# A change to a kernel

A Trainium2 kernel in raw Bass. Each change is traced through the code before it is run; then its result is given, and at the end why.

## The inputs

From the reference program:

~~~python
kernel_name = 'mk_audio_tower_d1_tok_audfeat512_r4_d92cd5'
~~~

The reference program's inputs, by name, type and shape:

~~~text
x: float32 [16, 750, 128]
L0_tok_W1: float32 [128, 512]
L0_tok_b1: float32 [512]
L0_tok_W2: float32 [512, 512]
L0_tok_b2: float32 [512]
L0_tok_W3: float32 [512, 1]
L0_tok_b3: float32 [1]
L0_attn_gamma: float32 [128]
L0_attn_beta: float32 [128]
L0_attn_wq1: float32 [512, 128]
L0_attn_wqd: float32 [512, 3]
L0_attn_wk1: float32 [512, 128]
L0_attn_wkd: float32 [512, 3]
L0_attn_wv1: float32 [512, 128]
L0_attn_wvd: float32 [512, 3]
L0_attn_wout: float32 [128, 512]
L0_ffn_gate_w: float32 [128, 16]
L0_ffn_w1: float32 [16, 128, 512]
L0_ffn_b1: float32 [16, 512]
L0_ffn_w2: float32 [16, 512, 128]
L0_ffn_b2: float32 [16, 128]
L0_ffn_sw1: float32 [128, 512]
L0_ffn_sb1: float32 [512]
L0_ffn_sw2: float32 [512, 128]
L0_ffn_sb2: float32 [128]
~~~

## The kernel

This version passes the check below. Parts that the changes do not touch are left out, as marked.

~~~python
import concourse.bass as bass
from concourse import mybir
from contextlib import ExitStack
F32 = mybir.dt.float32
I32 = mybir.dt.int32
U32 = mybir.dt.uint32
BF16 = mybir.dt.bfloat16
ALU = mybir.AluOpType
ACT = mybir.ActivationFunctionType
AX_X = mybir.AxisListType.X
B, T, C = 16, 750, 128
N = T // 2
PT_ = 125
TT_, NT = T // PT_, N // PT_
# ... lines 15 to 17 left out
E = 16
TOK = B * N
CAP = TOK // E
ROW = C + E
# ... lines 22 to 25 left out
def wait(eng, sem, value):
    if isinstance(value, int) and value <= 0:
        return
    eng.wait_ge(sem, value)
# ... lines 30 to 37 left out
def build(nc, x, tW1, tb1, tW2, tb2, tW3, tb3, gamma, beta, wq1, wqd, wk1, wkd, wv1, wvd, wout,
          gate_w, ew1, eb1, ew2, eb2, sw1, sb1, sw2, sb2, out):
    ctx = ExitStack()
    with ctx:
        ctx.enter_context(nc.allow_non_contiguous_dma(reason="short vectors, once"))
        def sb(name, shape, dt=F32):
            return ctx.enter_context(nc.sbuf_tensor(name, shape, dt))
        mid = ctx.enter_context(ExitStack())
        def sbm(name, shape, dt=F32):
            return mid.enter_context(nc.sbuf_tensor(name, shape, dt))
        def sem(name):
            return ctx.enter_context(nc.semaphore(name))
        z_dram = nc.dram_tensor("z_scratch", (B, DC, T), F32, kind="Internal").ap()
        table = nc.dram_tensor("token_table", (TOK, ROW), F32, kind="Internal").ap()
        probs_dram = nc.dram_tensor("probs_scratch", (B, E, N), F32, kind="Internal").ap()
        table_b = table.rearrange("(b n) c -> b n c", n=N)
        bank = [ctx.enter_context(nc.psum_tensor(f"bank{i}", [128, 512], F32)) for i in range(8)]
        ident = sb("ident", [128, 128])
# ... lines 56 to 60 left out
        idx = sb("idx", [PT_, E, NT], U32)
# ... lines 62 to 64 left out
        before = sb("before", [128, 128])
# ... lines 66 to 73 left out
        sb2b = sbm("sb2b", [PT_, C])
# ... lines 75 to 78 left out
        Hall = sbm("Hall", [PT_, B, NT, C])
        tTall = sbm("tTall", [128, TOK])
        out_rows = out.rearrange("b n c -> (b n) c")
        with ExitStack() as one:
            def sb_(name, shape, dt=F32):
                return one.enter_context(nc.sbuf_tensor(name, shape, dt))
            def sem(name):
                return one.enter_context(nc.semaphore(name))
# ... lines 87 to 102 left out
            X = sb_("X", [PT_, 2, TT_, C])
# ... lines 104 to 107 left out
            s_w = sem("s_tok_weights")
# ... lines 109 to 132 left out
            def _(sp):
                sp.dma_start(X[:, 0], x[0].rearrange("(k p) c -> p k c", p=PT_)).then_inc(s_x[0], 16)
                sp.dma_start(W1[:], tW1).then_inc(s_w, 16)
                sp.dma_start(b1c[:], tb1.rearrange("(m p) -> p m", p=128)).then_inc(s_w, 16)
                sp.dma_start(W2[:], tW2.rearrange("(k p) n -> p k n", p=128)).then_inc(s_w, 16)
                sp.dma_start(b2c[:], tb2.rearrange("(m p) -> p m", p=128)).then_inc(s_w, 16)
                sp.dma_start(w3c[:], tW3.rearrange("(m p) o -> p (m o)", p=128)).then_inc(s_w, 16)
                sp.dma_start(b3c[:], tb3.rearrange("(o n) -> o n", o=1).broadcast_to([B, 1])).then_inc(s_w, 16)
# ... lines 141 to 152 left out
                sp.dma_start(sb2b[:], sb2.rearrange("(o n) -> o n", o=1).broadcast_to([PT_, C])).then_inc(s_w2, 16)
                sp.dma_start(X[:, 1], x[1].rearrange("(k p) c -> p k c", p=PT_)).then_inc(s_x[1], 16)
                with sp.Fori(0, B // 2) as i:
# ... lines 156 to 170 left out
            def _(pool):
                nc.gpsimd.memset(ident[:], 0.0).then_inc(s_pool, 1)
                pool.wait_ge(s_pool, 1)
                nc.gpsimd.affine_select(out=ident[:], in_=ident[:], compare_op=ALU.not_equal, fill=1.0, base=0,
# ... lines 175 to 186 left out
                for h, slope in enumerate(slopes(HEADS)):
                    nc.gpsimd.tensor_scalar(nbias[:, h], dist[:], slope, None, ALU.mult).then_inc(s_pool, 1)
# ... lines 189 to 192 left out
                nc.gpsimd.tensor_scalar(qkd[:, 0], qkd[:, 0], -(DH ** -0.5), None, ALU.mult).then_inc(s_prep, 1)
                for a in range(3):
                    for m in range(DC):
                        nc.gpsimd.tensor_scalar(wvtap[:, a, m], wraw[:, 2, m], vd[:, m, a:a + 1], None,
                                                ALU.mult).then_inc(s_prep, 1)
# ... lines 198 to 201 left out
            def _(pe):
                def layer1(g, p):
                    pe.wait_ge(s_xt, g + 1)
                    for m in range(DC):
                        wait(pe, s_g1, 4 * g + m - 1)
                        nc.tensor.matmul(bank[2 + m % 2][:, :N], W1[:, m * 128:(m + 1) * 128], xT[:, p],
                                         start=True, stop=True).then_inc(s_h1, 1)
                def layer2(g, p, ms):
                    pe.wait_ge(s_g1, 4 * g + 4)
                    for m in ms:
                        wait(pe, s_g2, 4 * g + m - 1)
                        for k in range(DC):
                            last = nc.tensor.matmul(bank[4 + m % 2][:, :N], W2[:, k, m * 128:(m + 1) * 128],
                                                    h1[:, p, k], start=(k == 0), stop=(k == DC - 1))
                        last.then_inc(s_h2, 1)
                def layer3(g, p):
                    pe.wait_ge(s_g2, 4 * g + 4)
                    wait(pe, s_zc, g - 1)
                    for c in range(DC):
                        last = nc.tensor.matmul(bank[6 + p][32 * c:32 * c + 32, :N], w3rep[:, c], h2[:, p, c],
# ... lines 222 to 224 left out
                pe.wait_ge(s_w, 16 * TOK_W)
                pe.wait_ge(s_w3, 1)
                pe.wait_ge(s_x[0], 16)
                for k in range(3):
                    last = nc.tensor.transpose(bank[0][:, k * PT_:(k + 1) * PT_], X[:, 0, k], ident[:PT_, :PT_])
                last.then_inc(s_xp, 1)
                layer1(0, 0)
                def two_batches(i):
                    for s in range(4):
# ... lines 234 to 238 left out
                        for k in range(3):
                            last = nc.tensor.transpose(bank[1 - p][:, k * PT_:(k + 1) * PT_],
                                                       X[:, nxt // 2, 3 * (nxt % 2) + k], ident[:PT_, :PT_])
# ... lines 242 to 247 left out
                with pe.Fori(1, B // 2) as i:
# ... lines 249 to 252 left out
                for n, (src, _) in enumerate(jobs):
                    wait(pe, s_wc, n - 3)
                    nc.tensor.transpose(bank[n % 4][:, 0:128], src, ident[:]).then_inc(s_wt, 1)
                pe.wait_ge(s_zsum, 8)
                for n in range(2):
                    for k in range(TT_):
                        col = (n * TT_ + k) * B
                        last = nc.tensor.transpose(bank[4][:PT_, col:col + B],
                                                   cs[:, 1 - n + k * PT_:1 - n + (k + 1) * PT_], ident[:B, :B])
                last.then_inc(s_cp, 1)
            @block.scalar
            def _(act):
                def gelu1(g, p):
                    for m in range(DC):
# ... lines 267 to 269 left out
                        nc.scalar.activation(h1[:, p, m], bank[2 + m % 2][:, :N], ACT.Gelu,
                                             bias=b1c[:, m:m + 1]).then_inc(s_g1, 1)
                def gelu2(g, p, ms):
                    for m in ms:
# ... lines 274 to 276 left out
                        nc.scalar.activation(h2[:, p, m], bank[4 + m % 2][:, :N], ACT.Gelu,
                                             bias=b2c[:, m:m + 1]).then_inc(s_g2, 1)
                act.wait_ge(s_w, 16 * TOK_W)
# ... lines 280 to 287 left out
                with act.Fori(1, B // 2) as i:
# ... lines 289 to 292 left out
            def _(dve):
                def copy_x(g, p):
                    dve.wait_ge(s_xp, g + 1)
                    wait(dve, s_h1, 4 * g - 4)
                    nc.vector.tensor_copy(xT[:, p], bank[p][:, :N]).then_inc(s_xt, 1)
                dve.wait_ge(s_w, 16 * TOK_W)
                nc.vector.tensor_copy(w3rep[:], w3c[:, :, None].broadcast_to([128, DC, 32])).then_inc(s_w3, 1)
                copy_x(0, 0)
                with dve.Fori(0, B // 2) as i:
                    for s in range(4):
# ... lines 303 to 309 left out
                        nc.vector.tensor_copy(zsb[:, p], bank[6 + p][:, :N]).then_inc(s_zc, 1)
                for n, (_, dst) in enumerate(jobs):
                    dve.wait_ge(s_wt, n + 1)
                    nc.vector.tensor_copy(dst, bank[n % 4][:, 0:128]).then_inc(s_wc, 1)
                dve.wait_ge(s_zl, 16)
                for c in range(1, DC):
                    nc.vector.tensor_tensor(zrow[:, 0], zrow[:, 0], zrow[:, c], ALU.add).then_inc(s_zsum, 1)
                    dve.wait_ge(s_zsum, c)
                dve.wait_ge(s_sig, 1)
                nc.vector.tensor_scalar(imp[:], imp[:], TEMP, None, ALU.add).then_inc(s_zsum, 1)
# ... lines 320 to 324 left out
                nc.vector.tensor_scalar(imp[:], imp[:], isum[:, 1:2], float(N), ALU.mult, ALU.mult).then_inc(s_zsum, 1)
                dve.wait_ge(s_zsum, 7)
                dve.wait_ge(s_pool, 8)
                nc.vector.tensor_tensor_scan(cs[:, 1:T + 1], ones_t[:], imp[:], 0.0, ALU.mult,
                                             ALU.add).then_inc(s_zsum, 1)
                dve.wait_ge(s_cp, 1)
                nc.vector.tensor_copy(csT[:].rearrange("p k b -> p (k b)"), bank[4][:PT_, :2 * TT_ * B])
        with ExitStack() as two:
            def sb_(name, shape, dt=F32):
                return two.enter_context(nc.sbuf_tensor(name, shape, dt))
            def sem(name):
                return two.enter_context(nc.semaphore(name))
# ... lines 337 to 342 left out
            X2 = sb_("X2", [PT_, 2, TT_, C])
# ... lines 344 to 355 left out
            n1 = sb_("n1", [PT_, NT, C])
            n2 = sb_("n2", [PT_, NT, C])
# ... lines 358 to 368 left out
            row = sb_("row", [PT_, NT, ROW])
# ... lines 370 to 375 left out
            bS, bT, bO = (bank[0], bank[1]), (bank[2], bank[3]), bank[4]
            G0, G1, G2 = bank[5], bank[6], bank[7]
# ... lines 378 to 399 left out
            s_tp = sem("s_probs_transposed_in_psum")
# ... lines 401 to 423 left out
            def bodies(eng, body):
                for b in range(FIRST, LOOP0):
                    body(b, b % 2)
                with eng.Fori(LOOP0, LOOP1 - 1, 2) as i:
# ... lines 428 to 432 left out
            def _(sp):
                def body(b, u):
# ... lines 435 to 446 left out
                    if valid(m):
                        sp.wait_ge(s_tt, m + 1)
                        sp.dma_start(tTall[:, bass.ds(m * N, N)], tT[:]).then_inc(s_tts, 16)
# ... lines 450 to 459 left out
            def _(pe):
# ... lines 461 to 471 left out
                def transpose_probs(b, h):
# ... lines 473 to 475 left out
                    for i in range(NT):
                        last = nc.tensor.transpose(bT[0][:PT_, i * PT_:(i + 1) * PT_],
                                                   P[:, h % 4, SEG[ORDER.index(i)]:SEG[ORDER.index(i)] + PT_],
                                                   ident[:PT_, :PT_])
                    last.then_inc(s_tp, 1)
                    wait(pe, s_pt1, n)
                    for at, (i, j) in enumerate(((1, 1), (2, 1), (2, 2))):
                        f = SEG[ORDER.index(i)] + j * PT_
                        last = nc.tensor.transpose(bT[1][:PT_, at * PT_:(at + 1) * PT_], P[:, h % 4, f:f + PT_],
                                                   ident[:PT_, :PT_])
                    last.then_inc(s_tp, 1)
# ... lines 487 to 518 left out
                def pool_tokens(m, u):
# ... lines 520 to 523 left out
                    for t in range(NT):
                        for k in range(TT_):
                            last = nc.tensor.matmul(G2[:PT_, t * C:(t + 1) * C], Wt[:, k, t * PT_:(t + 1) * PT_],
                                                    X2[:, u, k], start=(k == 0), stop=(k == TT_ - 1))
                    last.then_inc(s_ein, 1)
                def transpose_tokens(src, done):
                    for t in range(NT):
                        last = nc.tensor.transpose(G2[:, t * PT_:(t + 1) * PT_], src[:, t, 0:C], ident[:PT_, :PT_])
                    last.then_inc(done, 1)
                def body(b, u):
                    v_ = 1 - u
                    for h in range(HEADS):
# ... lines 536 to 549 left out
                        if h == 1 and valid(b - 2):
# ... lines 551 to 553 left out
                            for t in range(NT):
                                last = nc.tensor.transpose(G1[:E, t * PT_:(t + 1) * PT_], row[:, t, C:ROW],
                                                           ident[:PT_, :PT_])
# ... lines 557 to 561 left out
                        if h == 3 and valid(b - 1):
# ... lines 563 to 565 left out
                            for t in range(NT):
                                for c in range(DC):
                                    last = nc.tensor.matmul(G2[:PT_, t * C:(t + 1) * C],
# ... lines 569 to 592 left out
            def _(act):
                def body(b, u):
                    for h in range(HEADS):
# ... lines 596 to 604 left out
                        if valid(m):
                            n, hh = 8 * m + (h - 2) % 8, (h - 2) % 4
                            act.wait_ge(s_tp, 2 * n + 2)
# ... lines 608 to 650 left out
            def _(pool):
                nc.gpsimd.memset(xnT[:, :, 0:2], 0.0).then_inc(s_pad, 1)
                def rsqrt(ve, r, mv, sem_, n, dve_sem, dve_n):
                    wait_apart(pool, dve_sem, dve_n, s_on[1])
                    nc.gpsimd.tensor_scalar(ve[:], mv[:, :, 1], EPS, None, ALU.add).then_inc(sem_, 1)
# ... lines 656 to 670 left out
            def _(dve):
# ... lines 672 to 677 left out
                def ln_apply(dst, src, mv, r, s):
                    for t in range(NT):
                        nc.vector.tensor_scalar(dst[:, t, 0:C], src(t), mv[:, t, 0:1], r[:, t:t + 1],
                                                ALU.subtract, ALU.mult).then_inc(s, 1)
                def body(b, u):
                    for h in range(HEADS):
                        m = b if h else b - 1
                        if valid(m):
# ... lines 686 to 689 left out
                            for q, i in enumerate(ORDER):
                                w = (i + 1) * PT_
                                nc.vector.tensor_scalar(P[:, hh, SEG[q]:SEG[q] + w], P[:, hh, SEG[q]:SEG[q] + w],
                                                        prec[:, hh, q:q + 1], None, ALU.mult).then_inc(s_pn, 1)
                        if valid(b):
                            n = 8 * b + h
                            wait(dve, s_tp, 2 * (n - 3))
                            for q, i in enumerate(ORDER):
# ... lines 698 to 700 left out
                                nc.vector.tensor_tensor_reduce(
                                    out=P[:, h % 4, SEG[q]:SEG[q] + w], in0=bS[min(q, 1)][:PT_, at:at + w],
                                    in1=nbias[:, h, (2 - i) * PT_:N], scale=1.0, scalar=MASKED, op0=ALU.add,
                                    op1=ALU.min, accum_out=nmax[:, h % 4, q:q + 1]).then_inc(s_s, 1)
                        m = b if h >= 2 else b - 1
                        if valid(m):
                            n, hh = 8 * m + (h - 2) % 8, (h - 2) % 4
                            dve.wait_ge(s_tp, 2 * n + 1)
                            wait(dve, s_pv, 4 * m + ((h - 2) % 8) // 2 - 1)
                            nc.vector.tensor_copy(PT[:, hh, 0:N], bT[0][:PT_, :N]).then_inc(s_pt0, 1)
                        if h == 0 and valid(b - 2):
# ... lines 712 to 717 left out
                            nc.vector.tensor_tensor(row[:, :, C:ROW], lg[:],
                                                    lrec[:, :, None].broadcast_to([PT_, NT, E]),
                                                    ALU.mult).then_inc(s_lf, 1)
                        m, c = (b, 3) if h == 0 else (b + 1, h // 2 - 1)
                        if h % 2 == 0 and valid(m):
                            for q in range(2):
# ... lines 724 to 726 left out
                                nc.vector.scalar_tensor_tensor(out=tap1[:, q], in0=ps[:, 1:N + 1],
                                                               scalar=qkd[:, q, c, 1:2], in1=tap0[:, q],
                                                               op0=ALU.mult, op1=ALU.add).then_inc(s_t1, 1)
                                dve.wait_ge(s_t1, n + 1)
                                wait(dve, s_sp, 16 * (m - 1) + 4 * c + 4)
                                nc.vector.scalar_tensor_tensor(out=QK[:, q, c], in0=ps[:, 2:N + 2],
                                                               scalar=qkd[:, q, c, 2:3], in1=tap1[:, q],
                                                               op0=ALU.mult, op1=ALU.add).then_inc(s_qk, 1)
                        if h == 1 and valid(b + 2):
                            m, base = b + 2, (2 * LN + 1) * (b + 2)
                            dve.wait_ge(s_ein, m + 1)
                            nc.vector.tensor_copy(Hall[:, m], G2[:PT_, :NT * C].rearrange("p (t c) -> p t c", c=C)
# ... lines 739 to 761 left out
                        if h == 3 and valid(b - 1):
                            m, base = b - 1, (LN + 1) * (b - 1)
                            dve.wait_ge(s_wo, m + 1)
                            nc.vector.tensor_tensor(Hall[:, m], Hall[:, m],
                                                    G2[:PT_, :NT * C].rearrange("p (t c) -> p t c", c=C),
                                                    ALU.add).then_inc(s_g, 1)
# ... lines 768 to 797 left out
        with ExitStack() as three:
            def sb_(name, shape, dt=F32):
                return three.enter_context(nc.sbuf_tensor(name, shape, dt))
            def sem(name):
                return three.enter_context(nc.semaphore(name))
            TOPBIT = 29
            hS = sb_("hS", [128, 2, DC, N])
            oS = sb_("oS", [PT_, 2, NT, C])
# ... lines 806 to 813 left out
            s_hr = sem("s_shared_h_ready")
# ... lines 815 to 822 left out
            def _(pool):
# ... lines 824 to 828 left out
            def _(sp):
                with sp.Fori(0, B // 2) as i:
# ... lines 831 to 837 left out
            def _(pe):
                def total(n):
                    pe.wait_ge(s_n, n + 1)
                    nc.tensor.matmul(bank[4][:, 0:1], same[:], cnt[:, 0:1], start=True, stop=True).then_inc(s_tot, 1)
                pe.wait_ge(s_i, 2)
                with pe.Fori(0, B // 2) as i:
                    for u in range(2):
                        b = 2 * i + u
                        for m in range(DC):
                            if m >= 2:
                                pe.wait_ge(s_hr, 4 * b + m - 1)
                            elif u == 1:
                                pe.wait_ge(s_hr, 8 * i + 4)
                            else:
                                pe.wait_ge(s_hr, 8 * i)
                            nc.tensor.matmul(bank[m % 2][:, :N], SW1[:, m * 128:(m + 1) * 128],
                                             tTall[:, bass.ds(b * N, N)], start=True, stop=True).then_inc(s_h, 1)
                        total(2 * b)
                        pe.wait_ge(s_hr, 4 * b + 4)
                        pe.wait_ge(s_yr, 2 * b)
                        for t in range(NT):
                            for k in range(DC):
                                last = nc.tensor.matmul(bank[2 + u][:PT_, t * C:(t + 1) * C],
# ... lines 861 to 865 left out
            def _(act):
                with act.Fori(0, B // 2) as i:
                    for u in range(2):
                        b = 2 * i + u
                        for m in range(DC):
# ... lines 871 to 873 left out
                            nc.scalar.activation(hS[:, u, m], bank[m % 2][:, :N], ACT.Gelu_apprx_tanh,
                                                 bias=sb1c[:, m:m + 1]).then_inc(s_hr, 1)
            @block.vector
            def _(dve):
                def count(n):
                    nc.vector.tensor_scalar(flags[:], probsT[:], cand[:, 0:1].bitcast(F32), 0.0, ALU.is_ge, ALU.add,
                                            accum_out=cnt[:, 0:1]).then_inc(s_n, 1)
                def decide(n, k):
                    dve.wait_ge(s_tot, n + 1)
                    nc.vector.scalar_tensor_tensor(out=grow[:], in0=bank[4][:, 0:1], scalar=float(CAP),
                                                   in1=step[:, k:k + 1], op0=ALU.is_ge, op1=ALU.mult).then_inc(s_thr, 1)
# ... lines 885 to 904 left out
                with dve.Fori(0, B // 2) as i:
                    for u in range(2):
# ... lines 907 to 910 left out
                        nc.vector.tensor_tensor(oS[:, u], bank[2 + u][:PT_, :NT * C].rearrange(
                            "p (t c) -> p t c", c=C), Hall[:, b], ALU.add).then_inc(s_yr, 1)
                        dve.wait_ge(s_yr, 2 * b + 1)
                        nc.vector.tensor_tensor(oS[:, u], oS[:, u], sb2b[:, None, :].broadcast_to([PT_, NT, C]),
                                                ALU.add).then_inc(s_yr, 1)
                        decide(2 * b + 1, 1)
        mid.close()
        with ExitStack() as lst:
            def sb_(name, shape, dt=F32):
                return lst.enter_context(nc.sbuf_tensor(name, shape, dt))
            def sem(name):
                return lst.enter_context(nc.semaphore(name))
# ... lines 923 to 964 left out
            def _(pool):
# ... lines 966 to 973 left out
            def _(sp):
# ... lines 975 to 987 left out
            def _(pe):
                pe.wait_ge(s_sel, 2)
                nc.tensor.matmul(bank[5][:, 0:1], same[:], cnt[:, 1:2], start=True, stop=True)
                nc.tensor.matmul(bank[5][:, 1:2], before[:], cnt[:, 2:3], start=True, stop=True).then_inc(s_m, 1)
                pe.wait_ge(s_sel, 8)
                nc.tensor.matmul(bank[6][:, 0:1], before[:], place[:, 2 * N - 1:2 * N], start=True,
                                 stop=True).then_inc(s_m, 1)
                pe.wait_ge(s_sel, 9)
                for j in range(TILES):
                    last = nc.tensor.transpose(bank[j // 3][:PT_, (j % 3) * 128:(j % 3 + 1) * 128],
                                               chosen[:, j * PT_:(j + 1) * PT_], ident[:])
                last.then_inc(s_m, 1)
                pe.wait_ge(s_hot, HOT)
                pe.wait_ge(s_c, 5)
                def collect(n, first, final):
                    for g in range(E // GE):
                        c0 = n * E + g * GE
                        last = nc.tensor.matmul(bank[g][:, 0:SLOT * GE],
                                                hotA2[:, bass.ds(c0 * 2 * AW, GE * 2 * AW)],
                                                hotB[:, :, bass.ds(c0, GE)], start=first, stop=final)
                    return last
                hotA2 = hotA[:].rearrange("p c v a -> p (c v a)")
                collect(0, True, False)
                with pe.Fori(1, TILES * PAIRS - 1) as n:
                    collect(n, False, False)
                collect(TILES * PAIRS - 1, False, True).then_inc(s_m, 1)
                pe.wait_ge(s_hot, HOT_LISTS + 1)
                nc.tensor.transpose(bank[5][:PT_, :E * NT], idxf[:], ident[:E * NT, :E * NT]).then_inc(s_m, 1)
            @block.vector
            def _(dve):
                dve.wait_ge(s_c, 4)
                nc.vector.tensor_scalar(over[:], probsT[:], thr[:, 0:1].bitcast(F32), 0.0, ALU.is_gt, ALU.add,
                                        accum_out=cnt[:, 1:2]).then_inc(s_sel, 1)
                nc.vector.tensor_scalar(tied[:], probsT[:], thr[:, 0:1].bitcast(F32), 0.0, ALU.is_equal, ALU.add,
                                        accum_out=cnt[:, 2:3]).then_inc(s_sel, 1)
                dve.wait_ge(s_sel, 2)
                nc.vector.tensor_tensor_scan(ties[:], ones_r[:], tied[:], 0.0, ALU.mult, ALU.add).then_inc(s_sel, 1)
                dve.wait_ge(s_m, 1)
                nc.vector.tensor_scalar(room[:, 0:1], bank[5][:, 0:1], -1.0, float(CAP), ALU.mult,
                                        ALU.add).then_inc(s_sel, 1)
                dve.wait_ge(s_sel, 4)
                nc.vector.tensor_tensor(room[:, 1:2], room[:, 0:1], bank[5][:, 1:2], ALU.subtract).then_inc(s_sel, 1)
                dve.wait_ge(s_sel, 5)
                nc.vector.scalar_tensor_tensor(out=ties[:], in0=ties[:], scalar=room[:, 1:2], in1=tied[:],
                                               op0=ALU.is_le, op1=ALU.mult).then_inc(s_sel, 1)
                dve.wait_ge(s_sel, 6)
                nc.vector.tensor_tensor(chosen[:], over[:], ties[:], ALU.add).then_inc(s_sel, 1)
                dve.wait_ge(s_sel, 7)
                nc.vector.tensor_tensor_scan(place[:], ones_r[:], chosen[:], 0.0, ALU.mult, ALU.add).then_inc(s_sel, 1)
                dve.wait_ge(s_sel, 8)
                dve.wait_ge(s_m, 2)
                nc.vector.scalar_tensor_tensor(out=chosen[:], in0=place[:], scalar=bank[6][:, 0:1], in1=chosen[:],
                                               op0=ALU.add, op1=ALU.mult).then_inc(s_sel, 1)
                dve.wait_ge(s_m, 3)
                for n in range(2):
                    nc.vector.tensor_scalar(slot[:, n * 384:(n + 1) * 384], bank[n][:PT_, :384], -1.0, None,
                                            ALU.add).then_inc(s_hot, 1)
                dve.wait_ge(s_hot, 2)
                nc.vector.tensor_scalar(slot_a[:], slot[:], 5, None, ALU.arith_shift_right).then_inc(s_hot, 1)
                nc.vector.tensor_scalar(slot_b[:], slot[:], SLOT - 1, None, ALU.bitwise_and).then_inc(s_hot, 1)
                dve.wait_ge(s_hot, 4)
                nc.vector.tensor_copy(fa[:], slot_a[:]).then_inc(s_hot, 1)
                nc.vector.tensor_copy(fb[:], slot_b[:]).then_inc(s_hot, 1)
                nc.vector.tensor_copy(tcol[:].rearrange("p (j s e) -> p j s e", j=TILES, e=E),
                                      tidx[:].rearrange("p s j -> p j s")[:, :, :, None].broadcast_to(
                                          [PT_, TILES, PAIRS, E])).then_inc(s_hot, 1)
                dve.wait_ge(s_hot, 7)
                for a in range(NA):
                    nc.vector.tensor_scalar(hotA[:, :, 0, a], fa[:], float(a), pidx[:, 0:1], ALU.is_equal,
                                            ALU.mult).then_inc(s_hot, 1)
                    nc.vector.scalar_tensor_tensor(out=hotA[:, :, 1, a], in0=fa[:], scalar=float(a), in1=tcol[:],
                                                   op0=ALU.is_equal, op1=ALU.mult).then_inc(s_hot, 1)
                for s in range(SLOT):
                    nc.vector.tensor_scalar(hotB[:, s], fb[:], float(s), None, ALU.is_equal).then_inc(s_hot, 1)
                nc.vector.tensor_scalar(diagi[:], diagi[:], 5, None, ALU.arith_shift_right).then_inc(s_i, 1)
                dve.wait_ge(s_i, 1)
                nc.vector.tensor_scalar(diag[:], diagi[:], 0.0, None, ALU.is_equal).then_inc(s_i, 1)
                dve.wait_ge(s_i, 2)
                dve.wait_ge(s_m, 4)
                for g in range(E // GE):
                    nc.vector.tensor_tensor(picked[:, g], bank[g][:, :SLOT * GE].rearrange("p (b e) -> p b e", e=GE),
                                            diag[:, None, :].broadcast_to([128, SLOT, GE]),
                                            ALU.mult).then_inc(s_hot, 1)
                dve.wait_ge(s_hot, HOT_LISTS - 1)
                nc.vector.reduce_sum(lists[:].rearrange("p g b -> p (g b)"),
                                     picked[:].rearrange("p g b e -> p (g b) e"), AX_X).then_inc(s_hot, 1)
                dve.wait_ge(s_ll, 16 * 2 * E)
                nc.vector.scalar_tensor_tensor(out=idxf[:], in0=listp[:, 1], scalar=float(PT_), in1=listp[:, 0],
                                               op0=ALU.mult, op1=ALU.add).then_inc(s_hot, 1)
                dve.wait_ge(s_m, 5)
                nc.vector.tensor_copy(idx[:].rearrange("p e k -> p (e k)"), bank[5][:PT_, :E * NT])
        with ExitStack() as four:
            def sb_(name, shape, dt=F32):
# ... lines 1081 to 1105 stand in the diff
            @block.sync
            def _(sp):
                def load(e, u):
                    sp.dma_start(EW1[:, u], ew1[e]).then_inc(s_w[u], 16)
                    sp.dma_start(EW2[:, u], ew2[e].rearrange("(k p) n -> p k n", p=128)).then_inc(s_w[u], 16)
                    sp.dma_start(EB1[:, u], eb1[e].rearrange("(m p) -> p m", p=128)).then_inc(s_w[u], 16)
                    sp.dma_start(EB2[:, u], eb2[e].rearrange("(o n) -> o n", o=1).broadcast_to([PT_, C])
                                 ).then_inc(s_w[u], 16)
                for u in range(2):
# ... lines 1115 to 1166 stand in the diff
                                                        hE[:, u, k, t * PT_:(t + 1) * PT_], EW2[:, u, k],
                                                        start=(k == 0), stop=(k == DC - 1))
# ... lines 1169 to 1203 stand in the diff
_INS = ['x', 'L0_tok_W1', 'L0_tok_b1', 'L0_tok_W2', 'L0_tok_b2', 'L0_tok_W3', 'L0_tok_b3', 'L0_attn_gamma',
        'L0_attn_beta', 'L0_attn_wq1', 'L0_attn_wqd', 'L0_attn_wk1', 'L0_attn_wkd', 'L0_attn_wv1', 'L0_attn_wvd',
        'L0_attn_wout', 'L0_ffn_gate_w', 'L0_ffn_w1', 'L0_ffn_b1', 'L0_ffn_w2', 'L0_ffn_b2', 'L0_ffn_sw1',
        'L0_ffn_sb1', 'L0_ffn_sw2', 'L0_ffn_sb2']
_OUTS = [((B, N, C), 'float32')]
def kernel(**inputs):
    import numpy as _np
    import concourse.bacc as _bacc
    from concourse import mybir as _mybir
    from concourse.bass_utils import run_bass_kernel_spmd as _run
    nc = _bacc.Bacc("TRN2", target_bir_lowering=False, num_devices=1)
    arrays, args = {}, []
    for name in _INS:
        a = _np.ascontiguousarray(inputs[name])
        arrays[f"in_{name}_dram"] = a
        args.append(nc.dram_tensor(f"in_{name}_dram", a.shape, _mybir.dt.from_np(a.dtype), kind="ExternalInput").ap())
    for i, (shape, dtype) in enumerate(_OUTS):
        dt = _mybir.dt.from_np(_np.dtype(dtype))
        args.append(nc.dram_tensor(f"out_{i}_dram", shape, dt, kind="ExternalOutput").ap())
    build(nc, *args)
    r = _run(nc, [arrays], core_ids=[0])
    got = tuple(r.results[0][f"out_{i}_dram"] for i in range(len(_OUTS)))
    return got[0]
~~~

## The check

Each version is built for the chip and then run in the instruction-level simulator with its race detector on. The run must end, and the outputs must be finite and agree with the reference within bounds. A version can fail by a data race, a semaphore race, a deadlock, NaN or inf, wrong values, a read of memory that it has not written, or a refusal by the build. The simulator fills memory that was never written with NaN and refuses most reads of bytes that still belong to an earlier tile. The race detector takes semaphore waits and drains, with what follows from them, as order. Queue order serves between TensorE's matmuls and transposes, except in the row-tile case below; on another engine it does not order a compute instruction's write after an earlier compute instruction's read, whatever the distance. It also counts as data races, when nothing orders them, two engines on one PSUM bank and 32-partition quadrant, reads included; two matmuls from different row tiles of one tiling mode into one bank and quadrant; and two Pool instructions in which different Q7 cores both read or both write the same 16 partitions, the cores being counted from each operand's start partition. A wait on an engine's compute instruction covers its earlier compute instructions. Most reads of SBUF or PSUM bytes last written under another tensor's name are refused, padding included.

## Change 1, to the kernel above

~~~diff
--- before.py
+++ after.py
@@ -1081,25 +1081,28 @@
                 return four.enter_context(nc.sbuf_tensor(name, shape, dt))
             def sem(name):
                 return four.enter_context(nc.semaphore(name))
+            RING = 4
             EW1 = sb_("EW1", [128, 2, D])
             EW2 = sb_("EW2", [128, 2, DC, C])
             EB1 = sb_("EB1", [128, 2, DC])
             EB2 = sb_("EB2", [PT_, 2, C])
-            ids = [[sb_(f"ids{u}{k}", [PT_, 1], U32) for k in range(NT)] for u in range(2)]
-            tok = sb_("tok", [PT_, 2, NT, ROW])
+            ids = [[sb_(f"ids{r}_{k}", [PT_, 1], U32) for k in range(NT)] for r in range(RING)]
+            tok = sb_("tok", [PT_, RING, NT, ROW])
             tokT = sb_("tokT", [128, 2, N])
             hE = sb_("hE", [128, 2, DC, N])
             score = sb_("score", [PT_, 2, NT])
             yE = sb_("yE", [PT_, 2, NT, C])
             s_w = [sem(f"s_expert_weights{u}") for u in range(2)]
             s_id = sem("s_ids_ready")
-            s_ga = [sem(f"s_tokens_gathered{u}") for u in range(2)]
+            s_ga = [sem(f"s_tokens_gathered{r}") for r in range(RING)]
             s_tp = sem("s_tokT_in_psum")
             s_tc = sem("s_tokT_ready")
+            s_scr = sem("s_scores_taken")
             s_h = sem("s_expert_h_in_psum")
             s_hr = sem("s_expert_h_ready")
             s_y = sem("s_expert_y_in_psum")
-            s_ys = sem("s_expert_y_steps")
+            s_yb = sem("s_expert_y_biased")
+            s_ys = sem("s_expert_y_scored")
             s_sc = sem("s_scattered")
             s_on = [sem(f"s_waits_passed{n}") for n in range(2)]
             block = four.enter_context(nc.Block())
@@ -1115,52 +1118,55 @@
                     load(u, u)
                 with sp.Fori(1, E // 2) as i:
                     for u in range(2):
-                        sp.wait_ge(s_ys, 4 * (2 * i + u - 1))
-                        sp.wait_ge(s_hr, 4 * (2 * i + u - 1))
+                        sp.wait_ge(s_yb, 2 * i + u - 1)
                         load(2 * i + u, u)
             @block.gpsimd
             def _(pool):
-                def gather(e, u):
+                def gather(e, r):
                     wait_apart(pool, s_id, e + 1, s_on[1])
                     for k in range(NT):
                         nc.gpsimd.indirect_dma_start(
-                            out=tok[:, u, k], out_offset=None, in_=table,
-                            in_offset=bass.IndirectOffsetOnAxis(ap=ids[u][k][:, 0:1], axis=0)).then_inc(s_ga[u], 16)
-                def scatter(e, u):
-                    pool.wait_ge(s_ys, 4 * e + 4)
+                            out=tok[:, r, k], out_offset=None, in_=table,
+                            in_offset=bass.IndirectOffsetOnAxis(ap=ids[r][k][:, 0:1], axis=0)).then_inc(s_ga[r], 16)
+                def scatter(e, r):
+                    pool.wait_ge(s_ys, NT * (e + 1))
                     wait_apart(pool, s_sc, 16 * NT * e, s_on[1])
                     for k in range(NT):
                         nc.gpsimd.indirect_dma_start(
-                            out=out_rows, out_offset=bass.IndirectOffsetOnAxis(ap=ids[u][k][:, 0:1], axis=0),
-                            in_=yE[:, u, k], in_offset=None, compute_op=ALU.add,
+                            out=out_rows, out_offset=bass.IndirectOffsetOnAxis(ap=ids[r][k][:, 0:1], axis=0),
+                            in_=yE[:, r % 2, k], in_offset=None, compute_op=ALU.add,
                             bounds_check=TOK - 1, oob_is_err=True).then_inc(s_sc, 16)
                 gather(0, 0)
-                with pool.Fori(0, E // 2) as i:
-                    gather(2 * i + 1, 1)
-                    scatter(2 * i, 0)
-                    gather(2 * i + 2, 0)
-                    scatter(2 * i + 1, 1)
+                gather(1, 1)
+                with pool.Fori(0, E // RING) as i:
+                    for r in range(RING):
+                        gather(RING * i + r + 2, (r + 2) % RING)
+                        scatter(RING * i + r, r)
                 pool.wait_ge(s_sc, 16 * NT * E)
-                pool.wait_ge(s_ga[0], 16 * NT * (E // 2 + 1))
+                for r in range(RING):
+                    pool.wait_ge(s_ga[r], 16 * NT * (E // RING + (r < 2)))
             @block.tensor
             def _(pe):
-                with pe.Fori(0, E // 2) as i:
-                    for u in range(2):
-                        e = 2 * i + u
-                        pe.wait_ge(s_ga[u], 16 * NT * (i + 1))
-                        pe.wait_ge(s_tc, e)
-                        for k in range(NT):
-                            last = nc.tensor.transpose(bank[6][:, k * PT_:(k + 1) * PT_], tok[:, u, k, 0:C],
-                                                       ident[:PT_, :PT_])
-                        last.then_inc(s_tp, 1)
-                        pe.wait_ge(s_w[u], 16 * 4 * (i + 1))
+                def transpose_tokens(e, r, turn):
+                    pe.wait_ge(s_ga[r], 16 * NT * (turn + 1))
+                    wait(pe, s_tc, e)
+                    for k in range(NT):
+                        last = nc.tensor.transpose(bank[6][:, k * PT_:(k + 1) * PT_], tok[:, r, k, 0:C],
+                                                   ident[:PT_, :PT_])
+                    last.then_inc(s_tp, 1)
+                transpose_tokens(0, 0, 0)
+                with pe.Fori(0, E // RING) as i:
+                    for r in range(RING):
+                        e, u = RING * i + r, r % 2
+                        pe.wait_ge(s_w[u], 16 * 4 * (2 * i + r // 2 + 1))
                         pe.wait_ge(s_tc, e + 1)
                         for m in range(DC):
                             pe.wait_ge(s_hr, 4 * e + (m - 1 if m >= 2 else 0))
                             nc.tensor.matmul(bank[m % 2][:, :N], EW1[:, u, m * 128:(m + 1) * 128], tokT[:, u],
                                              start=True, stop=True).then_inc(s_h, 1)
+                        transpose_tokens(e + 1, (r + 1) % RING, i + (r == RING - 1))
                         pe.wait_ge(s_hr, 4 * e + 4)
-                        pe.wait_ge(s_ys, 4 * e)
+                        pe.wait_ge(s_yb, e)
                         for t in range(NT):
                             for k in range(DC):
                                 last = nc.tensor.matmul(bank[2 + u][:PT_, t * C:(t + 1) * C],
@@ -1169,35 +1175,40 @@
                         last.then_inc(s_y, 1)
             @block.scalar
             def _(act):
-                with act.Fori(0, E // 2) as i:
-                    for u in range(2):
-                        e = 2 * i + u
+                with act.Fori(0, E // RING) as i:
+                    for r in range(RING):
+                        e, u = RING * i + r, r % 2
                         for m in range(DC):
                             act.wait_ge(s_h, 4 * e + m + 1)
                             nc.scalar.activation(hE[:, u, m], bank[m % 2][:, :N], ACT.Gelu_apprx_tanh,
                                                  bias=EB1[:, u, m:m + 1]).then_inc(s_hr, 1)
             @block.vector
             def _(dve):
-                def take_ids(e, u):
+                def take_ids(e, r):
                     for k in range(NT):
-                        last = nc.vector.tensor_copy(ids[u][k][:], idx[:, e, k:k + 1])
+                        last = nc.vector.tensor_copy(ids[r][k][:], idx[:, e, k:k + 1])
                     last.then_inc(s_id, 1)
+                def take_tokens(e, r, turn, column):
+                    dve.wait_ge(s_tp, e + 1)
+                    nc.vector.tensor_copy(tokT[:, r % 2], bank[6][:, :N]).then_inc(s_tc, 1)
+                    wait(dve, s_ys, NT * (e - 1))
+                    nc.vector.tensor_copy(score[:, r % 2], tok[:, r, :, bass.ds(C + column, 1)].rearrange(
+                        "p k o -> p (k o)")).then_inc(s_scr, 1)
                 take_ids(0, 0)
-                with dve.Fori(0, E // 2) as i:
-                    for u in range(2):
-                        e = 2 * i + u
-                        dve.wait_ge(s_sc, 16 * NT * e)
-                        take_ids(e + 1 if u == 0 else (2 * i + 2) % E, 1 - u)
-                        dve.wait_ge(s_tp, e + 1)
-                        nc.vector.tensor_copy(tokT[:, u], bank[6][:, :N]).then_inc(s_tc, 1)
-                        dve.wait_ge(s_ga[u], 16 * NT * (i + 1))
-                        nc.vector.tensor_copy(score[:, u], tok[:, u, :, bass.ds(C + e, 1)].rearrange(
-                            "p k o -> p (k o)"))
+                take_ids(1, 1)
+                take_tokens(0, 0, 0, 0)
+                with dve.Fori(0, E // RING) as i:
+                    for r in range(RING):
+                        e, u = RING * i + r, r % 2
+                        dve.wait_ge(s_sc, 16 * NT * (e - 1) if r else 16 * NT * RING * i)
+                        take_ids((e + 2) % E, (r + 2) % RING)
+                        take_tokens(e + 1, (r + 1) % RING, i + (r == RING - 1), (e + 1) % E)
                         dve.wait_ge(s_y, e + 1)
+                        dve.wait_ge(s_scr, e + 1)
                         nc.vector.tensor_tensor(yE[:, u], bank[2 + u][:PT_, :NT * C].rearrange(
                             "p (t c) -> p t c", c=C), EB2[:, u, None, :].broadcast_to([PT_, NT, C]),
-                            ALU.add).then_inc(s_ys, 1)
-                        dve.wait_ge(s_ys, 4 * e + 1)
+                            ALU.add).then_inc(s_yb, 1)
+                        dve.wait_ge(s_yb, e + 1)
                         for k in range(NT):
                             nc.vector.tensor_scalar(yE[:, u, k], yE[:, u, k], score[:, u, k:k + 1], None,
                                                     ALU.mult).then_inc(s_ys, 1)
~~~

### Trace

1. The hunks in order.
 - Hunk 1: `ids` and `tok` go from 2 to `RING = 4` slots, `s_ga` becomes four semaphores, `s_scr` and `s_yb` are new, and `s_ys` now counts only the score multiplies.
 - Hunk 2, SP: the reload waits on `s_yb` alone.
 - Pool: gathers run two experts ahead; `scatter` waits `NT * (e + 1)`.
 - PE: the transposes of expert e+1 into bank 6 move between layer 1 and layer 2 of e.
 - Hunk 3, ACT: four-way unroll. DVE: `take_ids` runs two ahead, `take_tokens` one ahead, the `s_ga` wait is gone, and the `s_sc` wait lags.

2. Space and names. One `tok` slot is 3 × 144 × 4 = 1728 B per partition, so growth is 3456 B plus six one-word `ids` tiles, which is small. Four more semaphores are added. The three gathers of a visit write every column of `tok[:, r, k]` before any read of that slot. `yE`, `score` and `tokT` keep their shapes and writers.

3. Gather counts. Slot of e is e % 4. PE calls `transpose_tokens(e + 1, (r + 1) % RING, i + (r == RING - 1))`. For e=0: slot 1, turn 0, so wait 48. For e=3: expert 4, slot 0, turn 1, wait 96. For e=15: expert 16, slot 0, turn 4, wait 240. Pool issues expert 16 at i=3, r=2 into slot 0, the fifth visit (0, 4, 8, 12, 16). Expert 17 goes to slot 1. The closing waits 48·5, 48·5, 48·4, 48·4 match.

4. Ids counts. `s_id` reaches 2 before the loop and e+3 at trip e. `gather(e+2)` waits e+3. At e=14 and 15 `take_ids` uses experts 0 and 1 into slots 0 and 1, and `s_id` ends at 18, which is what `gather(17)` asks for. These counts agree.

5. Can `take_ids(e+2)` overwrite ids still in use? Slot (r+2)%4 was last that of e-2, read by its gather and its scatter. The wait is `16 * NT * (e - 1)`, or `48·4i = 48e` at r=0. Since `scatter(e-1)` is preceded by a wait for 48(e-1), that value means all three DMAs of scatter e-2 have ended; no partial increments of a later scatter can fill it. For e=6: wait 240, scatters 0 to 4 done, and slot 0 held expert 4. The gather of e-2 is behind `s_tp`. Trips 0 and 1 write slots 2 and 3, unused.

6. Can `gather(e+2)` overwrite `tok` before its readers end? The readers of slot e-2 are the PE transposes and the DVE score copy. The gather follows `s_id`, raised at DVE trip e. By then trip e-1 has passed `dve.wait_ge(s_scr, e)` in its numbering, covering scores 0 to e-1, and `s_tp` at least e+1, covering the transposes. For e=2, gather 4 into slot 0: trip 0 waited `s_scr` 1, so score 0 is read. This holds.

7. The DVE no longer waits on `s_ga` before reading scores from `tok`. Is the read ordered after the gather? `dve.wait_ge(s_tp, e + 1)` follows PE transposes which come after `pe.wait_ge(s_ga[r], ...)` for the same slot and turn. The full count of all three DMAs is behind it, so the order follows transitively.

8. `tokT` and bank 6. `take_tokens(e+1)` writes `tokT[:, (e+1)%2]`, last read by layer 1 of e-1. The `s_tp` it awaits (e+2) is raised after layer 1 of e on PE, where the Trainium skill's tensor-engine page says MATMULs complete in program order; so the reads are over. Bank 6 is rewritten by the transposes of e+1 only after `wait(pe, s_tc, e)` with its argument e+1, hence after the copy of expert e. The first call skips the wait with 0.

9. `score`. Slot (e+1)%2 was read by the multiplies of e-1. The wait in `take_tokens(e+1)` is `NT * e`, which is exactly all multiplies through e-1. For e=2: 6, experts 0 and 1. Queue order on DVE would not have sufficed, but this wait does. The multiplies of e read `score` after `s_scr >= e+1`.

10. `yE[:, u]`. At e it is overwritten while scatter e-2 may read it. The wait at the trip's start says scatter e-2 has ended. The bias add is followed by `dve.wait_ge(s_yb, e + 1)` before the in-place multiply, and `scatter(e)` waits for 3(e+1). For e=15 this is 48 and the DVE total is 48.

11. Weights. SP loads expert x=2i+u after `s_yb >= x-1`, so the bias add of x-2 is done. That add waited on `s_y`, so layers 1 and 2 of x-2 are done on PE, and PE had waited for `s_hr` 4(x-2)+4, so ACT is past `EB1`. `EB2` was read by the add itself. PE waits `64·(2i + r//2 + 1)`: expert 15 gives 64·8, eight loads in slot 1. This matches.

12. PSUM and `hE`. Layer 2 waits `s_yb >= e`; bank 2+u was last read by the add of e-2. Meanwhile the DVE reads neither bank 2 nor bank 3. Banks 0 and 1 keep their `s_hr` waits. ACT writes `hE[:, u]` after `s_h` of e, which on PE follows layer 2 of e-2.

13. Is there a cycle of waits? DVE trip e needs scatter e-2 (e-1 at r=0), then `s_tp` e+2. PE reaches those transposes with `tokT` of e (DVE trip e-1) and gather e+1, which Pool issues at its trip e-1 before scatter e-1. Gather e+1 needs `take_ids` of trip e-1. At e=4 DVE needs scatter 3: Pool's gather 5 needs `s_id` 6, raised at trip 3, and `s_ys` 12 comes from trip 3. At the end, PE needs `s_tc` 16 for expert 16, raised at DVE trip 14. No cycle appears. The body of `wait_apart` is left out; its arguments have the same form.

14. Weighing. No step left a fault. The riskiest new access is the refill of a `tok` slot by `gather(e+2)`; Pool's wait on `s_id`, raised by `take_ids(e+2)` after the DVE's earlier score copies and its `s_tp` wait, closes it. The forecast is a pass, with some doubt left to unseen helpers and expressions.

Verdict before the run: it passes the check (chance of passing: 88 in 100).

### Result

The version passed the check.

## Why change 1 passed

A near version failed with a data race:

~~~text
RaceCondition: Single-core race (core 0)
WRITE(score) without proper synchronization with prior op READ(score) which is DVE instruction #2826, but this WRITE is only synchronized with DVE instructions through #2825.
Prior Instruction I-8913 : DVE TensorScalarPtr wait:S[s_expert_y_biased]>=R[DVE_tmp_8907] out=[dt.float32@yE_set:[[768, 125], [1, 128]]] in=[dt.float32@yE_set:[[768, 125], [1, 128]], dt.float32@score_set:[[6, 125], [1, 1]]] op0=AluOpType.mult reverse0=False op1=AluOpType.bypass reverse1=False apply_transpose=False is_tensor_scalar_addr=False is_scalar_tensor_tensor=False is_tensor_tensor_scan=False negate_second_output=False 
[cut]
~~~

From that version to this one:

~~~diff
--- before.py
+++ after.py
@@ -1130,5 +1130,5 @@
                             in_offset=bass.IndirectOffsetOnAxis(ap=ids[r][k][:, 0:1], axis=0)).then_inc(s_ga[r], 16)
                 def scatter(e, r):
-                    pool.wait_ge(s_ys, e + 1)
+                    pool.wait_ge(s_ys, NT * (e + 1))
                     wait_apart(pool, s_sc, 16 * NT * e, s_on[1])
                     for k in range(NT):
@@ -1192,4 +1192,5 @@
                     dve.wait_ge(s_tp, e + 1)
                     nc.vector.tensor_copy(tokT[:, r % 2], bank[6][:, :N]).then_inc(s_tc, 1)
+                    wait(dve, s_ys, NT * (e - 1))
                     nc.vector.tensor_copy(score[:, r % 2], tok[:, r, :, bass.ds(C + column, 1)].rearrange(
                         "p k o -> p (k o)")).then_inc(s_scr, 1)
@@ -1210,7 +1211,6 @@
                         dve.wait_ge(s_yb, e + 1)
                         for k in range(NT):
-                            last = nc.vector.tensor_scalar(yE[:, u, k], yE[:, u, k], score[:, u, k:k + 1], None,
-                                                           ALU.mult)
-                        last.then_inc(s_ys, 1)
+                            nc.vector.tensor_scalar(yE[:, u, k], yE[:, u, k], score[:, u, k:k + 1], None,
+                                                    ALU.mult).then_inc(s_ys, 1)
 _INS = ['x', 'L0_tok_W1', 'L0_tok_b1', 'L0_tok_W2', 'L0_tok_b2', 'L0_tok_W3', 'L0_tok_b3', 'L0_attn_gamma',
         'L0_attn_beta', 'L0_attn_wq1', 'L0_attn_wqd', 'L0_attn_wk1', 'L0_attn_wkd', 'L0_attn_wv1', 'L0_attn_wvd',
~~~

The place most easily broken is `score`, which has two slots while the new `take_tokens` runs one expert ahead. At trip e it writes `score[:, (e + 1) % 2]`, the slot that the three multiplies of expert e-1 read. Both sides are on the Vector engine, and the check states that queue order there does not order a write after an earlier read.

In this version the call for e+1 waits `NT * e`. Since every multiply increments `s_ys`, that value means experts 0 to e-1 are finished: at e=2 the wait is 6.

The near version had no such wait. Its message names WRITE(`score`) against a read in #2826, with order only through #2825. The printed instruction is a multiply that waits on `s_expert_y_biased`. It is likely the first of the three, and #2825 likely the bias add that this wait covers. The other waits stop short: `s_tp` covers only Vector work issued before the multiplies of e-1, and outside r=0 the `s_sc` wait reaches only scatter e-2.

Hunk 2 adds the missing wait, hunk 3 gives each multiply its own increment, and hunk 1 scales the scatter's count to match. An increment only on `last` with a wait in that count was not run.

On a chip. No chip run of this version is shown, and a pass in the simulator leaves that open.

The trace in hindsight. The forecast was right. Step 9 decided it: it names the multiplies of e-1 as the readers, recounts `NT * e` as 6 at e=2, and says that queue order on DVE would not have sufficed, which the near version's message bears out. Step 14 calls the refill of `tok` the riskiest access, while the near run failed on `score`, already closed in step 9. Step 13 rested on the left-out body of `wait_apart`; the pass settles that doubt for the simulator, and the absence of a cycle with it.

To carry over. When a copy into a two-slot buffer is moved one iteration ahead on the Vector engine, find the last reader of that slot on the same engine and check for a semaphore wait whose count covers that reader, since this check does not take queue order for a write after a read.
